# A change to a kernel

A Trainium2 kernel in raw Bass. Each change is traced through the code before it is run; then its result is given, and at the end why.

## The inputs

From the reference program:

~~~python
kernel_name = 'mk_gnn_ffn_d2_gnn_r8_ac5d8b'
~~~

The reference program's inputs, by name, type and shape:

~~~text
x: float32 [1250, 1024]
src: int32 [41250]
dst: int32 [41250]
edge_weight: float32 [41250]
L0_gnn_bias: float32 [1024]
L0_ffn_wg: float32 [1024, 8]
L0_ffn_w1: float32 [8, 1024, 512]
L0_ffn_b1: float32 [8, 512]
L0_ffn_w2: float32 [8, 512, 1024]
L0_ffn_b2: float32 [8, 1024]
L1_gnn_W: float32 [1024, 1024]
L1_gnn_b: float32 [1024]
L1_ffn_w1: float32 [4096, 1024]
L1_ffn_w2: float32 [1024, 4096]
~~~

## The kernel

This version passes the check below. Parts that the changes do not touch are left out, as marked.

~~~python
from contextlib import ExitStack
import concourse.bass as bass
from concourse import mybir
F32 = mybir.dt.float32
F16 = mybir.dt.float16
F8 = mybir.dt.float8e4
I32 = mybir.dt.int32
I16 = mybir.dt.int16
U32 = mybir.dt.uint32
ALU = mybir.AluOpType
ACT = mybir.ActivationFunctionType
AX = mybir.AxisListType
P = 128
N = 1250
D = 1024
NT = (N + P - 1) // P
LAST = N - (NT - 1) * P
NP = NT * P
KD = D // P
# ... lines 20 to 29 left out
FINAL = 1 + (E_EDGES + CAPW - 1) // CAPW
READY = [(P * (t + 1) + WB * WIN - 1) // (WB * WIN) - 1 for t in range(NT)]
NE = 8
# ... lines 33 to 36 left out
FH = 4096
# ... lines 38 to 42 left out
SW = 256.0
SH = 64.0
MAGIC = 12582912.0
TINY = 2.0 ** -9
LN_EPS = 1e-5
Q_EPS = 1e-5
class Steps:
    def __init__(self, eng, sem, base=0):
        self.eng, self.sem, self.base, self.n = eng, sem, base, 0
# ... lines 52 to 58 left out
def build_kernel(nc, x_in, src_in, dst_in, ew_in, bias0_in, wg_in, w1_in, b1_in, w2_in, b2_in,
                 gw_in, gb_in, f1_in, f2_in, out):
    ctx = ExitStack()
    with ctx:
        OFF_X = (nc.sbuf_base + 31) // 32 * 32
        OFF_MISC = OFF_X + NT * D * 4
        OFF_AT = OFF_MISC + 14336
        OFF_LN = OFF_AT + NT * NP * 3
        OFF_BIG = OFF_LN + 26624
        END = nc.sbuf_usable_end // 32 * 32
        OFF_HS = END - 2 * NT * D * 2
        cur = {"x": OFF_X, "misc": OFF_MISC, "ln": OFF_LN, "at": OFF_AT, "big": OFF_BIG}
        lim = {"x": OFF_MISC, "misc": OFF_AT, "at": OFF_LN, "ln": OFF_BIG, "big": END, "wide": OFF_HS, "late": OFF_LN,
               "route": OFF_HS}
        def sb(area, name, shape, dt):
            n = 1
            for d in shape[1:]:
                n *= d
            size = (n * (2 if dt == F16 else 1 if dt == F8 else 4) + 31) // 32 * 32
            off = cur[area]
            cur[area] = off + size
            assert cur[area] <= lim[area], (area, name, cur[area] - lim[area])
            return nc.alloc_sbuf_tensor_at(name, shape, dt, offset=off)
        def restart(area, off):
            cur[area] = off
        def sem(name):
            return ctx.enter_context(nc.semaphore(name))
# ... lines 86 to 90 left out
        ones32 = sb("misc", "ones32", [P, P], F32)
# ... lines 92 to 97 left out
        off_mv0 = cur["misc"]
        mv0 = sb("misc", "mv0", [P, NT, 2], F32)
        rstd0 = sb("misc", "rstd0", [P, NT], F32)
        off_colsum = cur["misc"]
# ... lines 102 to 105 left out
        abs_acc = sb("misc", "abs_acc", [P, 32], F32)
        sw = sb("misc", "sw", [P, 8], F32)
# ... lines 108 to 114 left out
        off_wg32 = cur["misc"]
        wg32 = sb("misc", "wg32", [P, KD, NE], F32)
        off_wgv = cur["misc"]
        wgv = sb("misc", "wgv", [P, KD, 4 * NE], F16)
        misc_mark = cur["misc"]
# ... lines 120 to 137 left out
        restart("ln", OFF_LN)
# ... lines 139 to 142 left out
        restart("ln", OFF_LN)
# ... lines 144 to 146 left out
        restart("ln", OFF_LN)
        gnat = sb("ln", "gnat", [P, 2, D], F32)
        gnh = sb("ln", "gnh", [P, 2, D], F16)
        at_h = sb("at", "at_h", [P, NT, NP], F16)
        at_l = sb("at", "at_l", [P, NT, NP], F8)
        wt_h = sb("big", "wt_h", [P, KD, D], F16)
        wt_l = sb("big", "wt_l", [P, KD, D], F16)
        abs_in = sb("big", "abs_in", [P, 2, 2048], F32)
        g_dst = sb("big", "g_dst", [P, 2, CAPW], I32)
        g_src = sb("big", "g_src", [P, 2, CAPW], I32)
        g_w = sb("big", "g_w", [P, 2, CAPW], F32)
        s_hi = sb("big", "s_hi", [P, CAPW], I32)
        s_lo = sb("big", "s_lo", [P, CAPW], I32)
        k_q = sb("big", "k_q", [P, CAPW], F32)
        k_v = sb("big", "k_v", [P, CAPW], F32)
        k_t = sb("big", "k_t", [P, CAPW], F32)
        k_z = sb("big", "k_z", [P, CAPW], F32)
        iota_f = sb("big", "iota_f", [P, CAPW], F32)
        tab = sb("big", "tab", [P, 2, 4, 2 * P], F16)
        iota_j = sb("big", "iota_j", [P, P, SLOTS], F16)
        big_mark = cur["big"]
        o_src = sb("big", "o_src", [P, 2, 2 * WB // SLOTS, P, SLOTS], F16)
        o_key = sb("big", "o_key", [P, 2, 2 * WB // SLOTS, 156, SLOTS], F16)
        v32 = sb("big", "v32", [P, KD, NE], F32)
        restart("big", big_mark)
        nat_i = sb("big", "nat_i", [P, 3, P + 1], I32)
        nat_h = sb("big", "nat_h", [P, 3, P + 2], F16)
        nat_e = sb("big", "nat_e", [P, 3, 2], F32)
        thr = sb("big", "thr", [P, NTH], F16)
        under = sb("big", "under", [P, 3, NTH], F16)
        edge = sb("big", "edge", [P, 3, NTH], F16)
        lt = sb("big", "lt", [P, 4, P], F32)
        inv = sb("big", "inv", [P, 3, P], F16)
        restart("big", OFF_BIG)
        wstage = sb("big", "wstage", [P, 4, 2048], F32)
        w1h = sb("big", "w1h", [P, KD, HID], F16)
# ... lines 183 to 194 stand in the diff
        scan_m = sb("route", "scan_m", [P, NE, 2 * NT], F32)
        iota_lo = sb("route", "iota_lo", [P, P, 2], F16)
        tok_f = sb("route", "tok_f", [P, 2 * NT], F32)
        valid_m = sb("route", "valid_m", [P, 2, NT, NE], F16)
        restart("ln", OFF_LN + 4 * D)
# ... lines 200 to 213 left out
        restart("ln", OFF_LN + 24 * D)
        rt = sb("ln", "rt", [P, 12, 2 * NT], F32)
        restart("big", OFF_HS)
        xs_all = sb("big", "xs_all", [P, NT, 2 * D], F16)
# ... lines 218 to 223 stand in the diff
        back_b = sb("big", "back_b", [P, D], F32)
        back = [back_a[:, 0, :], back_a[:, 1, :], back_a[:, 2, :], back_b[:, :]]
        restart("big", OFF_HS)
        hs_h = sb("big", "hs_h", [P, NT, D], F16)
        hs_l = sb("big", "hs_l", [P, NT, D], F16)
        cur["wide"] = OFF_LN
        w1q = sb("wide", "w1q", [P, KD // 2, FH, 2], F8)
        w2q = sb("wide", "w2q", [P, KF // 2, D, 2], F8)
        stage_mark = cur["wide"]
        fnat_a = sb("wide", "fnat_a", [P, 3, D], F32)
        restart("at", OFF_AT + NT * NP * 2)
# ... lines 235 to 238 left out
        restart("misc", off_wgv)
        sel = sb("misc", "sel", [P, NT, SEL], F16)
        restart("misc", off_wg32)
# ... lines 242 to 244 left out
        assert cur["misc"] <= off_wgv
        restart("misc", off_colsum)
        iota_s = sb("misc", "iota_s", [P, SEL], F16)
        restart("misc", off_mv0)
        real = sb("misc", "real", [P, 1], F32)
        restart("misc", misc_mark)
        gnl = sb("misc", "gnl", [P, 2, D], F16)
        restart("misc", misc_mark)
        fq = sb("misc", "fq", [P, 4, D], F8)
        restart("misc", misc_mark)
        xqt = sb("misc", "xqt", [P, 2, KD, P], F16)
        restart("wide", stage_mark)
        xn_f = sb("wide", "xn_f", [P, 2, D], F32)
        xq = sb("wide", "xq", [P, 2, D], F16)
        cur["late"] = OFF_AT
        hf = sb("late", "hf", [P, 2, FH], F32)
        restart("big", OFF_HS)
        hq = sb("big", "hq", [P, FH], F16)
        hqt = sb("big", "hqt", [P, 2, KF, P], F16)
        out_t = sb("big", "out_t", [P, 2, D], F32)
        ps = ctx.enter_context(nc.psum_tensor("ps", [P, 8, 512], F32))
# ... lines 266 to 308 left out
        s_absr = sem("s_absr")
        s_absinr = sem("s_absinr")
        s_abs = sem("s_abs")
# ... lines 312 to 325 left out
        s_wgv = sem("s_wgv")
# ... lines 327 to 333 stand in the diff
        s_mask = sem("s_mask")
# ... lines 335 to 347 left out
        s_g1 = sem("s_g1")
# ... lines 349 to 354 left out
        s_eout = [sem("s_eout0"), sem("s_eout1")]
# ... lines 356 to 362 stand in the diff
        s_deg = sem("s_deg")
# ... lines 364 to 369 left out
        s_swp = sem("s_swp")
        s_swm = sem("s_swm")
        s_swh = sem("s_swh")
# ... lines 373 to 378 left out
        s_atfix = sem("s_atfix")
# ... lines 380 to 400 left out
        R_GNN0, R_LIN1 = 0, NT
# ... lines 402 to 404 left out
        def moved(n):
            return n - R_LIN1 - FIRST
        def by_transfer(n):
            return n >= R_LIN1 + FIRST
        def parts(n, u):
            return xh[:, u, :], xl[:, u, :]
        def slot(n, u):
            return 1 if 2 <= n < R_LIN1 else u
# ... lines 413 to 415 left out
        def last_of(i, n, k=1):
# ... lines 417 to 422 stand in the diff
            if peeled < n:
# ... lines 424 to 437 left out
        def _(sp):
# ... lines 439 to 472 left out
            for i in range(NT):
                if i <= KD:
                    for u in range(2):
                        sp.wait_ge(s_abs, 2 * i + u + 1)
# ... lines 477 to 496 left out
            w1rows = gw_in.rearrange("(t p) d -> t p d", p=P)
# ... lines 498 to 513 stand in the diff
                        sp.wait_ge(s_wl, 4 * e + q + 1)
                        expert_piece(e + 1, q)
                for s in range(3):
                    u = (ep + s) % 2
                    sp.wait_ge(s_g2r, 3 + 6 * e + 2 * s + 2)
                    if s < 2:
                        sp.dma_start(expert_rows[e][s * P:s * P + SM[s], :], eo[0:SM[s], u, :]).then_inc(s_eout[u], 16)
# ... lines 521 to 528 stand in the diff
                    else:
                        rows, rest = expert_rows[e][s * P:s * P + 48, :], expert_rows[e][s * P + 48:CAP, :]
# ... lines 531 to 534 left out
                if not last_of(e, NE):
# ... lines 536 to 556 left out
            for i in range(NT):
                if by_transfer(R_LIN1 + i + 1) and i + 1 < NT:
                    rows_turned(R_LIN1 + i + 1)
                if i + 2 < NT and by_transfer(R_LIN1 + i + 2):
                    rows_out(R_LIN1 + i + 2)
# ... lines 562 to 573 left out
            sp.wait_ge(s_mmread, 2 + R_LIN1 + NT)
# ... lines 575 to 622 left out
        def _(pool):
# ... lines 624 to 649 left out
            g.memset(ones32[:, :], 1.0).then_inc(s_const, 1)
            pool.wait_ge(s_const, 5)
            g.affine_select(out=id32[:, :], in_=ones32[:, :], pattern=[[-1, P]], compare_op=ALU.is_equal,
# ... lines 653 to 661 left out
            more = pool.value_load(rounds_i[0:1, 0:1], min_val=1, max_val=FINAL)
            with pool.Fori(0, more) as r:
                gather(r + 1)
            for k in range(2):
                pool.wait_ge(s_gat[k], 48 * more + 48)
# ... lines 667 to 713 left out
            for u in range(2):
                pool.wait_ge(s_eout[u], 16 + 16 * 3 * NE // 2)
# ... lines 716 to 721 stand in the diff
                                        in_offset=bass.IndirectOffsetOnAxis(ap=slot_i[:, col:col + 1], axis=0)
                                        ).then_inc(s_back[n % 4], 16)
# ... lines 724 to 729 left out
        def _(pe):
            mm, tr = nc.tensor.matmul, nc.tensor.transpose
# ... lines 732 to 738 left out
            for shift in range(2):
                for k in range(2):
                    for a in range(3):
                        last = mm(ps[:, shift, 130 * k:130 * k + 130], edge[:, a, P * k + shift:P * k + shift + P],
# ... lines 743 to 746 left out
            mm(ps[0:1, 7, 0:2], flag16[:, 0:1], ones16[:, 0:2], start=True, stop=True).then_inc(s_flagp, 1)
# ... lines 748 to 755 left out
            def batch(r, b):
# ... lines 757 to 760 left out
                for w in range(WB):
                    bank, col = 2 * u + w // 4, w % 4 * P
                    for c in range(2):
                        one_src = o_src[:, u, (2 * w + c) // SLOTS, :, (2 * w + c) % SLOTS]
                        one_key = o_key[:, u, (2 * w + c) // SLOTS, :, (2 * w + c) % SLOTS]
                        last = mm(ps[:, bank, col:col + keys], one_src, one_key[:, 0:keys], start=(w % 4 == 0 and c == 0),
                                  stop=(w % 4 == 3 and c == 1 and b >= W_BATCHES), skip_group_check=True)
                        if b < W_BATCHES:
                            last = mm(ps[:, bank, col + NT * WIN:col + keys], one_src, one_key[:, keys:156], start=False,
                                      stop=(w % 4 == 3 and c == 1), skip_group_check=True)
                last.then_inc(s_batch, 1)
            def counts(r, t, part):
# ... lines 773 to 778 left out
                for old in (at_h, at_l):
                    for h in range(first * P, past * P, 512):
                        n = min(512, past * P - h)
                        mm(flat[:, h - first * P:h - first * P + n], id16[:, :], old[:, t, h:h + n],
                           start=(old is at_h), stop=False, skip_group_check=True)
                pe.wait_ge(s_bev, 2 + NB * r + READY[t] + 1)
                for k in range(first, past):
                    last = mm(flat[:, (k - first) * P:(k - first + 1) * P], st_c[:, k, dst], id16[:, :], start=False,
                              stop=(k % 4 == 3 or k == past - 1), skip_group_check=True)
                if part == 1 and t < KD:
                    pe.wait_ge(s_wg, 32)
                    for k in range(KD):
                        last = mm(flat[:, 512:512 + NE], st_w[:, k, dst], wg32[:, k, :], start=(k == 0), stop=(k == KD - 1))
                last.then_inc(s_piece, 1)
            def weights(r, t):
# ... lines 794 to 799 left out
                for old in (wt_h, wt_l):
                    for h in range(0, D, 512):
                        mm(flat[:, h:h + 512], id16[:, :], old[:, t, h:h + 512], start=(old is wt_h), stop=False,
                           skip_group_check=True)
                for k in range(KD):
                    last = mm(flat[:, k * P:(k + 1) * P], st_w[:, k, dst], id32[:, :], start=False, stop=(k % 4 == 3),
# ... lines 806 to 829 left out
            def kept_busy(n):
                for _ in range(n):
                    mm(ps[:, 0, :], id16[:, :], at_h[:, 0, 0:512], start=True, stop=True)
            def transposes(n, u):
# ... lines 834 to 840 left out
                if n in (R_GNN0, R_LIN1):
# ... lines 842 to 854 left out
            def weight_piece(n):
# ... lines 856 to 859 left out
                    last = tr(bank16(4 + n % 4)[:, k * P:(k + 1) * P], packed[:, k * P:(k + 1) * P], id16[:, :])
# ... lines 861 to 867 stand in the diff
                              start=(k == 0), stop=(k == NT - 1))
                if k == NT - 1:
                    last.then_inc(s_hsc, 1)
            def product(n, u, rh, rl):
                wait_turned(n)
                pe.wait_ge(s_mmread, n + 1)
# ... lines 874 to 879 stand in the diff
                        moved_rows(n - R_LIN1 - 1)
                    if n == R_LIN1 + NT - 1 and k in (2, 5):
                        weight_piece(k // 5)
                    if k == KD - 1 and n < R_LIN1:
                        logits_of(n, u)
                    for a, (lhs, rhs) in enumerate(((xth, rh), (xth, rl), (xtl, rh))):
                        for h in range(2):
                            last = mm(ps[:, 2 * u + h, :], lhs[:, u, k, :], rhs[:, k, h * 512:(h + 1) * 512],
# ... lines 888 to 894 left out
            def logits_of(i, u):
                b = 6 + group(i)
                at = 4 * NE * (i - GROUPS[group(i)][0])
                if i == 0:
                    pe.wait_ge(s_wgv, 2)
                    mm(ps[:, 7, 0:2 * KD * NE], ones32[:, :], wgb[:, :, :, :].rearrange("p a k e -> p (a k e)"),
# ... lines 901 to 903 left out
                for k in range(KD):
                    for a, lhs in enumerate((xth, xtl)):
                        last = mm(ps[:, b, at:at + 4 * NE], lhs[:, u, k, :], wgv[:, k, :],
# ... lines 907 to 914 left out
            mm(ps[:, 0, 0:2 * NT * NE], tri[:, :], masks, start=True, stop=True)
            mm(ps[:, 1, 0:2 * NT * NE], ones16[:, :], masks, start=True, stop=True).then_inc(s_cum, 1)
            pe.wait_ge(s_mmread, 2 + R_GNN0 + NT)
            for i in range(NT):
                for b in range(NT):
                    for a, t in enumerate((at_h, at_l)):
                        last = mm(ps[:, 3, i:i + 1], t[:, b, i * P:(i + 1) * P], ones16[:, 0:1],
# ... lines 922 to 924 left out
            for n in range(2 * NT):
                last = mm(ps[:, 2, 0:3 * NE], oh_lo[:, n // 2, :, n % 2], oh_hi2[:, n, :], start=(n == 0), stop=(n == 2 * NT - 1))
# ... lines 927 to 939 left out
            def w1_t(i):
                u = i % 2
                pe.wait_ge(s_gnh, i + 1)
                pe.wait_ge(s_wth, i + 1)
                for k in range(KD):
                    tr(bank16(4)[:, k * P:(k + 1) * P], gnh[:, u, k * P:(k + 1) * P], id16[:, :])
                pe.wait_ge(s_gnl, 2 + i + 1)
                pe.wait_ge(s_wtl, i + 1)
                for k in range(KD):
                    last = tr(bank16(5)[:, k * P:(k + 1) * P], gnl[:, u, k * P:(k + 1) * P], id16[:, :])
                last.then_inc(s_wtp, 1)
            def ranks():
                pe.wait_ge(s_cflag, 1)
                mm(ps[:, 3, 0:NT], tri[:, :], cflag[:, :], start=True, stop=True)
                mm(ps[:, 3, 16:16 + NT], ones16[:, :], cflag[:, :], start=True, stop=True).then_inc(s_crank, 1)
            def ranked(h, bank):
# ... lines 956 to 960 left out
                mm(rows, id16[:, LAST - 2:LAST - 2 + SEL], at_h[:, NT - 1, 512 * h:512 * h + n], start=True, stop=False)
                for b in range(NT):
                    last = mm(rows, sel[:, b, :], at_l[:, b, 512 * h:512 * h + n], start=False, stop=(b == NT - 1))
                last.then_inc(s_atc, 1)
            def expert(e, ep):
# ... lines 966 to 968 left out
                for hb in range(KH):
                    pe.wait_ge(s_g1r, 4 * e + hb + 1)
                    for k in range(KD):
                        for a, (lhs, rhs) in enumerate(((w1h, xdh), (w1h, xdl), (w1l, xdh))):
                            last = mm(ps[:, 6 + hb % 2, 0:CAP], lhs[:, k, hb * P:(hb + 1) * P], rhs[:, k, :],
                                      start=(k == 0 and a == 0), stop=(k == KD - 1 and a == 2))
                    last.then_inc(s_g1, 1)
                pe.wait_ge(s_wl, 4 * e + 4)
                for s in range(2):
                    m = SM[s]
                    for h in range(2):
                        if not last_of(e, NE) and 2 * s + h < 3:
                            gathered(e + 1, 2 * s + h)
                        pe.wait_ge(s_g2r, 6 * e + 2 * s + h + 1)
                        for k in range(KH):
# ... lines 984 to 986 left out
                            for a, (lhs, rhs) in enumerate(((hth, w2h), (hth, w2l), (htl, w2h))):
                                last = mm(ps[0:m, (2 * s + h) % 3, :], lhs[:, k, s * P:s * P + m],
                                          rhs[:, k, h * 512:(h + 1) * 512],
# ... lines 990 to 999 stand in the diff
                for k in range(KH):
                    for a, (lhs, rhs) in enumerate(((hth, w2h), (hth, w2l), (htl, w2h))):
                        for h in range(2):
                            last = mm(ps[64 * h:64 * h + m, 1 + h, :], lhs[:, k, 2 * P:2 * P + m],
                                      rhs[:, k, h * 512:(h + 1) * 512],
# ... lines 1005 to 1013 stand in the diff
                kept_busy(3)
# ... lines 1015 to 1020 left out
            normalised(R_LIN1, lambda i, u: product(R_LIN1 + i, u, gwt_h, gwt_l))
# ... lines 1022 to 1024 left out
            for i in range(NT):
# ... lines 1026 to 1028 left out
                for b in range(NT):
# ... lines 1030 to 1033 left out
                    for a, rhs in enumerate((hs_h, hs_l)):
                        for h in range(2):
                            last = mm(ps[:, 2 * u + h, :], at_h[:, b, i * P:(i + 1) * P], rhs[:, b, h * 512:(h + 1) * 512],
# ... lines 1037 to 1042 left out
            def ffn_in(i, u, first=False):
                pe.wait_ge(s_xqt, 16 * i + 16)
                for n in range(8):
# ... lines 1046 to 1049 left out
                    for k in range(KD):
                        last = mm(ps[:, n % 4, :], xqt[:, u, k, :], w1q[:, k // 2, n * 512:(n + 1) * 512, k % 2],
# ... lines 1052 to 1060 left out
            def ffn_out(i, u, turned=None, ahead=False):
# ... lines 1062 to 1066 left out
                for q in range(4):
# ... lines 1068 to 1074 left out
                    for k in range(8 * q, 8 * q + 8):
                        for h in range(2):
                            last = mm(ps[:, 4 + h, :], hqt[:, u, k, :], w2q[:, k // 2, h * 512:(h + 1) * 512, k % 2],
                                      start=(k == 0), stop=(k == KF - 1))
                last.then_inc(s_f2, 1)
            def last_out():
                for q in range(4):
# ... lines 1082 to 1084 left out
                    for k in range(8 * q, 8 * q + 8):
                        last = mm(ps[:, 0, :], hqt[:, 1, k, :], w2q[:, k // 2, 0:512, k % 2], start=(k == 0), stop=(k == KF - 1))
                last.then_inc(s_f2, 1)
                for k in range(KF):
                    last = mm(ps[:, 1, :], hqt[:, 1, k, :], w2q[:, k // 2, 512:D, k % 2], start=(k == 0), stop=(k == KF - 1))
# ... lines 1090 to 1105 left out
        def _(act):
            cp = nc.scalar.activation
            act.sem_inc(s_bev, 2)
            act.sem_inc(s_absr, 1)
            act.sem_inc(s_abs, 2)
# ... lines 1111 to 1115 left out
            def packed(r, k):
# ... lines 1117 to 1119 left out
                cp(pk[:, k, 2, :], g_w[:, k, :], ACT.Copy, scale=SW).then_inc(s_pka, 1)
# ... lines 1121 to 1123 left out
                cp(pk[:, k, 1, :], s_lo[:, :], ACT.Copy).then_inc(s_pka, 1)
            def distance(k):
                cp(k_q[:, :], g_dst[:, k, :], ACT.Square, bias=w_mid[:, k:k + 1]).then_inc(s_pka, 1)
            def second_table(r):
                act.wait_ge(s_piece, 1 + PLACES * r + 2)
                cp(tab[:, 1, :, :].rearrange("p a (w c) -> p a w c", c=2),
                   bank16(piece(1).start).rearrange("p (a c w) -> p a w c", a=4, c=2), ACT.Copy).then_inc(s_pd, 1)
            def batch(r, b):
# ... lines 1132 to 1140 left out
                if b < W_BATCHES:
                    top = sums[:, :, NT * WIN:(NT + KD) * WIN].rearrange("p w (k j) -> p k w j", j=WIN)
                    done = cp(st_w[:, :, ring(b)].rearrange("p k (w j) -> p k w j", j=WIN), top, ACT.Copy)
                done.then_inc(s_bev, 1)
            def abs_rows(e, j):
                act.wait_ge(s_absinr, 16 * (2 * e + j) + 16)
                hold(act)
                cp(abs_e[:, :], abs_e[:, :], ACT.Abs, accum_out=abs_acc[:, bass.ds(2 * e + j + 2, 1)]).then_inc(s_absr, 1)
            def abs_piece(m, u):
                act.wait_ge(s_absin[u], 8 * m - 8 * u + 16)
                hold(act)
                cp(abs_in[:, u, :], abs_in[:, u, :], ACT.Abs, accum_out=abs_acc[:, (16 + m) % 32:(16 + m) % 32 + 1]).then_inc(s_abs, 1)
            def counts(r, t, part):
# ... lines 1154 to 1157 left out
                cp(at_h[:, t, first * P:past * P], flat[:, 0:(past - first) * P], ACT.Copy).then_inc(s_pa, 1)
            def weights(r, t):
                pos = place(t, 1)
                act.wait_ge(s_piece, 1 + PLACES * r + pos + 1)
                cp(wt_h[:, t, :], ps[:, piece(pos), :].rearrange("p b c -> p (b c)"), ACT.Copy).then_inc(s_pa, 1)
            act.wait_ge(s_nil, 1)
            for old in (wt_h, wt_l):
                cp(old[:, :, :].rearrange("p t d -> p (t d)").bitcast(F32), zero[:, 0:1].to_broadcast([P, KD * D // 2]),
                   ACT.Copy).then_inc(s_zero, 1)
            act.wait_ge(s_nil, 2)
            act.wait_ge(s_iota, 7)
            for t in range(NT):
                last = cp(at_h[:, t, t * P:(t + 1) * P], id16[:, :], ACT.Copy)
            last.then_inc(s_loops, 1)
            cp(x[:, NT - 1, :], zero[:, 0:1].to_broadcast([P, D]), ACT.Copy).then_inc(s_loops, 1)
            act.wait_ge(s_rows, 1)
            with act.Fori(0, act.value_load(rounds_i[0:1, 0:1], min_val=1, max_val=FINAL)) as r:
                act.wait_ge(s_idx, r + 1)
                for k in range(2):
                    cp(seen[:, k, :], iota_f[:, :], ACT.Square, bias=far[:, k:k + 1]).then_inc(s_sq, 1)
# ... lines 1178 to 1196 left out
            def high(n, u):
                act.wait_ge(s_xn, n + 1)
                cp(parts(n, u)[0], xn[:, slot(n, u), :], ACT.Copy, scale=SX).then_inc(s_xh, 1)
            def y_high(i):
                act.wait_ge(s_yn, i + 1)
                cp(xs_all[:, i, 0:D], xn[:, 0, :], ACT.Copy, scale=SX).then_inc(s_yh, 1)
            def copy_high(n, u):
                act.wait_ge(s_th, turned(n) + 1)
                cp(xth[:, u, :, :].rearrange("p k c -> p (k c)"), bank16(4), ACT.Copy).then_inc(s_xth, 1)
# ... lines 1206 to 1210 left out
            def normalised(r, body):
# ... lines 1212 to 1215 left out
                if r == R_LIN1:
                    high(r + 1, 1)
                for i in range(NT):
# ... lines 1219 to 1227 left out
                    if turn and r == R_LIN1 and i > 0:
# ... lines 1229 to 1240 left out
            cp(rt[:, 1, 0:NT], rt[:, 0, 0:NT], ACT.Exp).then_inc(s_ex, 1)
            y_high(NT - 1)
            b1s = b1c[:, :, :].rearrange("p e h -> p (e h)")
            def split_high(e, q):
                act.wait_ge(s_wst[q], 16 * e + 16)
                w = w1h[:, 4 * q:4 * q + 4, :] if q < 2 else w2h[:, 2 * q - 4:2 * q - 2, :]
                cp(w.rearrange("p k h -> p (k h)"), wstage[:, q, :], ACT.Copy, scale=SW).then_inc(s_wh, 1)
            def gathered(e):
                for s in range(3):
                    m = SM[s]
                    act.wait_ge(s_gth, 3 * e + s + 1)
                    cp(xdh[:, :, s * P:s * P + m], bank16(4).rearrange("p (k c) -> p k c", k=KD)[:, :, 0:m],
# ... lines 1253 to 1268 stand in the diff
                    if hb == 0:
                        act.wait_ge(s_g2, 6 * e + 1)
                    cp(ht32[:, hb % 2, :], ps[:, 6 + hb % 2, 0:CAP], ACT.Relu, bias=b1s[:, bass.ds(4 * e + hb, 1)],
# ... lines 1272 to 1294 stand in the diff
            act.wait_ge(s_xstore, 16 * NT)
            act.wait_ge(s_small, 1)
            gathered(0)
            for q in range(2, 4):
                split_high(0, q)
            pairs(act, expert, NE)
            def h_high(i, u):
                act.wait_ge(s_mmread, 2 + R_LIN1 + i + 1)
                flat = hs_h[:, :, :].rearrange("p t d -> p (t d)")
                cp(flat[:, bass.ds(i * D, D)], h32[:, :], ACT.Copy, scale=dinv[:, 1, bass.ds(i, 1)]).then_inc(s_hsh, 1)
# ... lines 1305 to 1308 left out
            cp(at_h[spare, NT - 1, 0:1024], ps[spare, 6:8, :].rearrange("p b c -> p (b c)"), ACT.Copy).then_inc(s_atfix, 1)
            cp(at_h[spare, NT - 1, 1024:NP], ps[spare, 3, 0:NP - 1024], ACT.Copy).then_inc(s_atfix, 1)
            act.wait_ge(s_dinv2, 2)
            normalised(R_LIN1, h_high)
            act.wait_ge(s_mm, 1 + R_LIN1 + NT)
            for n in range(64):
# ... lines 1315 to 1318 left out
                if n < 32:
                    rows = blocks.rearrange("p (c z a b) -> p c a z b", c=KD // 2, a=2, b=2)
                    for a in range(2):
                        at = 256 * (n // 2) + P * a + 64 * (n % 2)
                        last = cp(w1q[:, :, at:at + 64, :], rows[:, :, a], ACT.Sign, saturate=False)
                    last.then_inc(s_fc, 1)
                else:
                    b, o = (n - 32) // 8, (n - 32) % 8
                    cp(w2p[:, 4 * b:4 * b + 4, 2 * P * o:2 * P * (o + 1)], blocks.rearrange("p (c z) -> p c z", c=KD // 2),
                       ACT.Sign, saturate=False).then_inc(s_fc, 1)
            def hidden_t(q, last):
                act.wait_ge(s_ht, 4 * last + q + 1)
                cp(hqt[:, last, 8 * q:8 * q + 8, :].rearrange("p k c -> p (k c)"), bank16(7 - q % 2), ACT.Copy).then_inc(s_hc, 1)
            def ffn_in(i):
                act.wait_ge(s_hq, i + 1)
                for n in range(8):
                    act.wait_ge(s_f1, 8 * i + n + 1)
                    cp(hf[:, i % 2, n * 512:(n + 1) * 512], ps[:, n % 4, :], ACT.Gelu, scale=fs[:, i % 2, 3:4]).then_inc(s_ge, 1)
# ... lines 1337 to 1348 left out
        def _(dve):
            v = nc.vector
            steps = Steps(dve, s_dv)
            def do(ins):
                steps.inc(ins)
                steps.wait()
# ... lines 1355 to 1360 left out
            dve.sem_inc(s_gnl, 2)
# ... lines 1362 to 1386 left out
            def first_edges(shift):
# ... lines 1388 to 1392 left out
                do(v.tensor_reduce(flag[:, 0:2], lt[:, 2 * shift:2 * shift + 2, :], AX.X, ALU.add))
# ... lines 1394 to 1403 left out
            do(v.tensor_reduce(flag[:, 6:7], inv[:, :, :].rearrange("p a c -> p (a c)"), AX.X, ALU.max))
            do(v.tensor_reduce(flag[:, 0:1], flag[:, 4:7], AX.X, ALU.add))
# ... lines 1406 to 1613 left out
            def gate_terms(g):
# ... lines 1615 to 1626 left out
                do(v.scalar_tensor_tensor(out=lg[:, t0:t1, 0, :], in0=lg[:, t0:t1, 1, :], scalar=1.0 / (SX * SW),
# ... lines 1628 to 1642 left out
            def gnn0(i, u):
                dve.wait_ge(s_biased, i + 1)
                dve.wait_ge(s_mm, 1 + R_GNN0 + i + 1)
                v.scalar_tensor_tensor(out=x[:, i, :], in0=pair_banks(u), scalar=1.0 / (SX * SW), in1=x[:, i, :],
                                       op0=ALU.mult, op1=ALU.add).then_inc(s_mmread, 1)
                dve.wait_ge(s_mmread, 2 + R_GNN0 + i + 1)
                statistics(10 + i if last_of(i, NT, 3) else 3 + 2 * i, i)
                if not last_of(i, NT, 3):
                    statistics(4 + 2 * i, i + 3, mv0)
                elif i == NT - 2:
                    small_weights()
                    do(v.reciprocal(std0[:, :], rstd0[:, :]))
# ... lines 1655 to 1681 left out
            do(v.tensor_reduce(rt[:, 2, :], loc3[:, :, :], AX.X, ALU.add))
# ... lines 1683 to 1705 left out
            do(v.reciprocal(gates[:, 0, :], rt[:, 10, 0:NT]))
# ... lines 1707 to 1713 left out
            def split_low(e, q):
                dve.wait_ge(s_wh, 4 * e + q + 1)
                hi, lo = (w1h, w1l) if q < 2 else (w2h, w2l)
                part = slice(4 * q, 4 * q + 4) if q < 2 else slice(2 * q - 4, 2 * q - 2)
                flat = "p k h -> p (k h)"
                v.scalar_tensor_tensor(out=lo[:, part, :].rearrange(flat), in0=wstage[:, q, :], scalar=SW,
                                       in1=hi[:, part, :].rearrange(flat), op0=ALU.mult, op1=ALU.subtract).then_inc(s_wl, 1)
# ... lines 1721 to 1725 left out
            def result_rows(e, ep, s, h):
# ... lines 1727 to 1734 left out
                v.scalar_tensor_tensor(out=eo[rows, u, cols], in0=ps[rows, (2 * s + h) % 3, :], scalar=1.0 / (SH * SW),
                                       in1=b2b[rows, cols], op0=ALU.mult, op1=ALU.add).then_inc(s_g2r, 1)
            def w1_low(i):
# ... lines 1738 to 1754 stand in the diff
                do(v.tensor_tensor_scan(crank[:, 1, :], ones32[:, 0:NT], crank[:, 0, :], 0.0, ALU.mult, ALU.add))
                do(v.tensor_tensor(crank[:, 2, :], crank[:, 1, :], crank[:, 0, :], ALU.subtract))
# ... lines 1757 to 1759 left out
                do(v.tensor_scalar(crank[:, 2, :], crank[:, 1, :], -1.0, None, ALU.add))
                dve.wait_ge(s_const, 16)
# ... lines 1762 to 1786 stand in the diff
            def low_rows(b):
                one = bass.ds(b, 1)
                v.tensor_reduce(cmax[:, one], at_h[:, one, :], AX.X, ALU.max).then_inc(s_cmax, 1)
            def expert(e, ep):
                if last_of(e, NE):
                    last_expert(e, ep)
                    return
                for hb in range(KH):
                    dve.wait_ge(s_hh, 4 * e + hb + 1)
                    v.tensor_tensor(htl[:, hb, :], ht32[:, hb % 2, :], hth[:, hb, :], ALU.subtract).then_inc(s_hl, 1)
                more = not last_of(e, NE)
                if more:
# ... lines 1799 to 1802 left out
                if more:
                    gathered(e + 1, 2)
                result_rows(e, ep, 0, 1)
                if more:
                    split_low(e + 1, 0)
                result_rows(e, ep, 1, 0)
                result_rows(e, ep, 1, 1)
                if more:
# ... lines 1811 to 1823 stand in the diff
            dve.wait_ge(s_xstore, 16 * NT)
            dve.wait_ge(s_asked, 1)
            split_low(0, 0)
            gathered(0, 0)
            split_low(0, 1)
            gathered(0, 1)
            gathered(0, 2)
            for q in range(2, 4):
                split_low(0, q)
            dve.wait_ge(s_deg, 1)
            v.tensor_copy(dinv[:, 1, :], ps[:, 3, 0:NT]).then_inc(s_degp, 1)
            dve.wait_ge(s_dinv, 1)
# ... lines 1836 to 1841 stand in the diff
                if k == 1:
                    dve.wait_ge(s_mix, 2 * i + 1)
# ... lines 1844 to 1854 left out
            def weight_piece(n):
# ... lines 1856 to 1859 left out
                v.tensor_scalar(fq[:, n % 4, :], fnat[n % NF], sw[:, 4 + m:5 + m], None, ALU.mult,
# ... lines 1861 to 1865 left out
            norm(R_LIN1, 0, 0)
            mixed(1, 1)
            low(R_LIN1, 0)
            mixed_statistics(1)
            copy_low(R_LIN1, 0)
            norm(R_LIN1, 1, 1)
            low(R_LIN1 + 1, 1)
            mixed(2, 0)
# ... lines 1874 to 1881 stand in the diff
                    rest_of_row(i - 1)
                if i + 3 < NT:
                    mixed(i + 3, 0)
                if i + 2 < NT:
                    low(R_LIN1 + i + 2, u)
                if 0 < i < NT - 1 and not by_transfer(R_LIN1 + i + 1):
                    dve.wait_ge(s_mm, R_LIN1 + i + 1)
                    copy_low(R_LIN1 + i + 1, 1 - u)
# ... lines 1890 to 1896 left out
                dve.wait_ge(s_mm, 1 + R_LIN1 + i + 1)
                v.scalar_tensor_tensor(out=h32[:, :], in0=pair_banks(u), scalar=1.0 / (SX * SW), in1=bias_b[:, :],
# ... lines 1899 to 1916 left out
            def quantise(i, u):
# ... lines 1918 to 1921 left out
                dq(v.tensor_reduce(fs[:, u, 0:1], xn_f[:, u, :], AX.X, ALU.max, apply_absolute_value=True))
                dq(v.tensor_scalar(fs[:, u, 1:2], fs[:, u, 0:1], Q_EPS, 1.0 / 127.0, ALU.max, ALU.mult))
                v.tensor_tensor(fs[:, u, 3:4], fs[:, u, 1:2], sw[:, 2:3], ALU.mult)
                dq(v.reciprocal(fs[:, u, 2:3], fs[:, u, 1:2]))
# ... lines 1926 to 1929 left out
            def quantise_hidden(i, u):
                qsteps.at(10 * i + 5 if last_of(i, NT) else 10 * i + 10)
                for n in range(8):
                    dve.wait_ge(s_ge, 4 + 8 * i + n + 1)
                    last = v.tensor_reduce(hm[:, u, n:n + 1], hf[:, u, n * 512:(n + 1) * 512], AX.X, ALU.max,
                                           apply_absolute_value=True)
                dq(last)
                dq(v.tensor_reduce(fs[:, u, 8:9], hm[:, u, :], AX.X, ALU.max))
                dq(v.tensor_scalar(fs[:, u, 9:10], fs[:, u, 8:9], Q_EPS, 1.0 / 127.0, ALU.max, ALU.mult))
                v.tensor_tensor(fs[:, u, 11:12], fs[:, u, 9:10], sw[:, 3:4], ALU.mult)
                dq(v.reciprocal(fs[:, u, 10:11], fs[:, u, 9:10]))
# ... lines 1941 to 1943 left out
                elif i > 1:
# ... lines 1945 to 1951 left out
            def ffn(i, u):
                quantise_hidden(i + 1, 1 - u)
                if not last_of(i, NT, 3):
# ... lines 1955 to 1993 left out
~~~

## The check

Each version is built for the chip and then run in the instruction-level simulator with its race detector on. The run must end, and the outputs must be finite and agree with the reference within bounds. A version can fail by a data race, a semaphore race, a deadlock, NaN or inf, wrong values, a read of memory that it has not written, or a refusal by the build. The simulator fills memory that was never written with NaN and refuses most reads of bytes that still belong to an earlier tile.

## Change 1, to the kernel above

~~~diff
--- before.py
+++ after.py
@@ -183,12 +183,12 @@
         w1l = sb("big", "w1l", [P, KD, HID], F16)
         w2h = sb("big", "w2h", [P, KH, D], F16)
         w2l = sb("big", "w2l", [P, KH, D], F16)
+        abs_e = sb("big", "abs_e", [P, 2048], F32)
         xdh = sb("big", "xdh", [P, KD, CAP], F16)
         xdl = sb("big", "xdl", [P, KD, CAP], F16)
         hth = sb("big", "hth", [P, KH, CAP], F16)
         htl = sb("big", "htl", [P, KH, CAP], F16)
         ht32 = sb("big", "ht32", [P, 2, CAP], F32)
-        abs_e = sb("big", "abs_e", [P, 2048], F32)
         cur["route"] = OFF_BIG + 49152
         logits = sb("route", "logits", [P, NT, NE], F32)
         wgb = sb("route", "wgb", [P, 2, KD, NE], F32)
@@ -218,6 +218,9 @@
         restart("big", OFF_BIG)
         gwt_h = sb("big", "gwt_h", [P, KD, D], F16)
         gwt_l = sb("big", "gwt_l", [P, KD, D], F16)
+        rows_mark = cur["big"]
+        gnat_w = sb("big", "gnat_w", [P, 4, D], F32)
+        restart("big", rows_mark)
         h32 = sb("big", "h32", [P, D], F32)
         back_a = sb("big", "back_a", [P, 3, D], F32)
         restart("big", END - 4 * D)
@@ -327,7 +330,6 @@
         s_sums = sem("s_sums")
         s_colsum = sem("s_colsum")
         s_lg = sem("s_lg")
-        s_lgr = sem("s_lgr")
         s_yn = sem("s_yn")
         s_yh = sem("s_yh")
         s_yl = sem("s_yl")
@@ -356,7 +358,7 @@
         s_eoh = [sem("s_eoh0"), sem("s_eoh1")]
         s_back = [sem(f"s_back{i}") for i in range(4)]
         s_mix = sem("s_mix")
-        s_gn = [sem("s_gn0"), sem("s_gn1")]
+        s_gn = [sem(f"s_gn{i}") for i in range(4)]
         s_gnh, s_gnl = sem("s_gnh"), sem("s_gnl")
         s_wtp = sem("s_wtp")
         s_wth, s_wtl = sem("s_wth"), sem("s_wtl")
@@ -417,6 +419,8 @@
             return isinstance(i, int) and i >= n - k
         def hold(eng):
             eng.sem_inc(s_held, 1)
+        def linear_rows(i):
+            return gnat_w[:, i - 2, :] if 2 <= i < 6 else gnat[:, i % 2, :]
         def pieces_of(i):
             return range(2 + 7 * i, min(9 + 7 * i, 64))
         def pairs(eng, body, n=NT, peeled=2):
@@ -498,16 +502,18 @@
             def w1_rows(i):
                 if i < 2:
                     sp.wait_ge(s_gtl, 3 * NE)
+                elif i < 6:
+                    sp.wait_ge(s_g1, 4 * NE)
                 else:
-                    sp.wait_ge(s_gnl, 2 + i - 1)
-                sp.dma_start(gnat[:, i % 2, :], w1rows[i]).then_inc(s_gn[i % 2], 16)
+                    sp.wait_ge(s_gnl, 2 + i - 3)
+                sp.dma_start(linear_rows(i), w1rows[i]).then_inc(s_gn[i % 4], 16)
             def abs_rows(e, j):
                 sp.wait_ge(s_absr, 2 * e + j + 1)
                 sp.dma_start(abs_e[:, :], f1_rest[e, j]).then_inc(s_absinr, 16)
             def expert(e, ep):
                 if last_of(e, NE):
-                    w1_rows(2)
-                    w1_rows(3)
+                    for i in range(2, 6):
+                        w1_rows(i)
                 else:
                     abs_rows(e, 0)
                     for q in range(4):
@@ -521,8 +527,7 @@
                         if s == 1 and not last_of(e, NE):
                             abs_rows(e, 1)
                         if last_of(e, NE):
-                            w1_rows(4 + 2 * s)
-                            w1_rows(5 + 2 * s)
+                            w1_rows(6 + s)
                         if s == 1 and isinstance(e, int) and e == NE - 2:
                             w1_rows(0)
                             w1_rows(1)
@@ -716,6 +721,8 @@
                 pool.wait_ge(s_eoh[u], 16 + 48 * NE // 2)
             for n in range(2 * NT):
                 col = (n % 2) * NT + n // 2
+                if n < 3:
+                    pool.wait_ge(s_gnl, 2 + n + 4)
                 if n >= 4:
                     pool.wait_ge(s_mix, n - 3)
                 pool.indirect_dma_start(out=back[n % 4], out_offset=None, in_=eo_d[:, :],
@@ -861,7 +868,7 @@
                 last.then_inc(s_ft, 1)
             def moved_rows(k):
                 if k == 0:
-                    pe.wait_ge(s_atfix, 2)
+                    pe.wait_ge(s_swh, 1)
                 pe.wait_ge(s_hsh, k + 1)
                 for h in range(2):
                     last = mm(ps[LAST - 2:LAST - 2 + SEL, 6 + h, :], sel[:, k, :], hs_h[:, k, h * 512:(h + 1) * 512],
@@ -874,6 +881,10 @@
                 for k in range(KD):
                     if k == 3 and n not in (R_LIN1 - 1, R_LIN1 + NT - 1) and not by_transfer(n + 1):
                         transposes(n + 1, 1 - u)
+                    if n == R_LIN1 + 3 and k == 4:
+                        pe.wait_ge(s_atfix, 2)
+                        pe.wait_ge(s_swp, 1)
+                        mm(ps[:, 7, 0:2], ones32[:, :], sw[:, 0:2], start=True, stop=True).then_inc(s_swm, 1)
                     if n == R_LIN1 + 4 and k >= 4:
                         moved_rows(k - 4)
                     if n > R_LIN1 + 4 and k == 4:
@@ -990,10 +1001,9 @@
                                           start=(k == 0 and a == 0), stop=(k == KH - 1 and a == 2))
                         last.then_inc(s_g2, 1)
                         if last_of(e, NE):
-                            w1_t(2 * s + h)
+                            if 2 * s + h < 2:
+                                w1_t(2 * s + h)
                             if s == 0 and h == 0:
-                                pe.wait_ge(s_swp, 1)
-                                mm(ps[:, 3, 32:34], ones32[:, :], sw[:, 0:2], start=True, stop=True).then_inc(s_swm, 1)
                                 ranks()
                 m = SM[2]
                 pe.wait_ge(s_g2r, 6 * e + 6)
@@ -1005,9 +1015,9 @@
                                       start=(k == 0 and a == 0), stop=(k == KH - 1 and a == 2))
                 last.then_inc(s_g2, 2)
                 if last_of(e, NE):
-                    for i in range(4, KD):
+                    for i in range(2, KD):
                         w1_t(i)
-                        if i < KD - 1:
+                        if 4 <= i < KD - 1:
                             ranked(i - 4, (6, 7, 3)[i - 4])
             for s in range(3):
                 gathered(0, s)
@@ -1253,16 +1263,14 @@
                        ACT.Copy).then_inc(s_gch, 1)
             def w1_high(i):
                 u = i % 2
-                act.wait_ge(s_gn[u], 16 * (i // 2) + 16)
+                act.wait_ge(s_gn[i % 4], 16 * (i // 4) + 16)
                 act.wait_ge(s_wtp, i + 1)
-                cp(gnh[:, u, :], gnat[:, u, :], ACT.Copy, scale=SW).then_inc(s_gnh, 1)
+                cp(gnh[:, u, :], linear_rows(i), ACT.Copy, scale=SW).then_inc(s_gnh, 1)
             def w1_part(i):
                 act.wait_ge(s_wl, 4 * NE)
                 act.wait_ge(s_wtp, 2 + i + 1)
                 cp(gwt_h[:, :, i * P:(i + 1) * P], bank16(4).rearrange("p (k c) -> p k c", k=KD), ACT.Copy).then_inc(s_wth, 1)
             def expert(e, ep):
-                if last_of(e, NE):
-                    w1_high(0)
                 for hb in range(KH):
                     act.wait_ge(s_g1, 4 * e + hb + 1)
                     act.wait_ge(s_hl, 4 * e + hb + 1)
@@ -1272,23 +1280,28 @@
                        scale=SH / (SX * SW)).then_inc(s_g1r, 1)
                     act.wait_ge(s_g1r, 2 + 4 * e + hb + 1)
                     cp(hth[:, hb, :], ht32[:, hb % 2, :], ACT.Copy).then_inc(s_hh, 1)
-                    if last_of(e, NE) and hb == 0:
-                        w1_high(1)
+                    if last_of(e, NE):
+                        if hb < 2:
+                            split_high(e, 2 + hb)
+                        else:
+                            w1_high(hb - 2)
                 if last_of(e, NE):
                     w1_part(0)
                     for i in range(2, KD):
                         w1_high(i)
                         w1_part(i - 1)
                     w1_part(KD - 1)
+                    abs_rows(e - 1, 1)
                 else:
                     gathered(e + 1)
                     for q in range(2):
                         split_high(e + 1, q)
                     abs_rows(e, 0)
                     act.wait_ge(s_g2, 1 + 6 * e + 6)
-                    for q in range(2, 4):
-                        split_high(e + 1, q)
-                    abs_rows(e, 1)
+                    if not last_of(e, NE, 2):
+                        for q in range(2, 4):
+                            split_high(e + 1, q)
+                        abs_rows(e, 1)
             for q in range(2):
                 split_high(0, q)
             act.wait_ge(s_toki, 1)
@@ -1738,17 +1751,12 @@
                 u = i % 2
                 dve.wait_ge(s_gnh, i + 1)
                 dve.wait_ge(s_wtp, i + 1)
-                v.scalar_tensor_tensor(out=gnl[:, u, :], in0=gnat[:, u, :], scalar=SW, in1=gnh[:, u, :],
+                v.scalar_tensor_tensor(out=gnl[:, u, :], in0=linear_rows(i), scalar=SW, in1=gnh[:, u, :],
                                        op0=ALU.mult, op1=ALU.subtract).then_inc(s_gnl, 1)
             def w1_part(i):
                 dve.wait_ge(s_wtp, 2 + i + 1)
                 v.tensor_copy(gwt_l[:, :, i * P:(i + 1) * P], bank16(5).rearrange("p (k c) -> p k c", k=KD)).then_inc(s_wtl, 1)
             def ranks():
-                dve.wait_ge(s_swm, 1)
-                do(v.tensor_scalar(sw[:, 2:4], ps[:, 3, 32:34], 1.0 / (D * FH), Q_EPS, ALU.mult, ALU.max))
-                do(v.tensor_scalar(sw[:, 6:8], sw[:, 2:4], 1.0 / TINY, None, ALU.mult))
-                v.reciprocal(sw[:, 4:6], sw[:, 6:8]).then_inc(s_swh, 1)
-                dve.wait_ge(s_swh, 1)
                 dve.wait_ge(s_crank, 1)
                 dve.wait_ge(s_cflag, 1)
                 do(v.tensor_copy(crank[:, 0, :], ps[:, 3, 16:16 + NT]))
@@ -1762,25 +1770,24 @@
                 v.tensor_tensor(sel[:, :, :], iota_s[:, :].unsqueeze(1).to_broadcast([P, NT, SEL]),
                                 crank[:, 2, :].unsqueeze(2).to_broadcast([P, NT, SEL]), ALU.is_equal).then_inc(s_sel, 1)
             def last_expert(e, ep):
-                dve.wait_ge(s_abs, 2 + 18)
-                dve.wait_ge(s_absr, 1 + 2 * (NE - 1))
-                v.tensor_reduce(sw[:, 0:2], abs_acc[:, :].rearrange("p (m n) -> p m n", m=2), AX.X, ALU.add).then_inc(s_swp, 1)
-                w1_low(0)
                 for hb in range(KH):
                     dve.wait_ge(s_hh, 4 * e + hb + 1)
                     v.tensor_tensor(htl[:, hb, :], ht32[:, hb % 2, :], hth[:, hb, :], ALU.subtract).then_inc(s_hl, 1)
-                    if hb == 0:
-                        w1_low(1)
+                    if hb < 2:
+                        split_low(e, 2 + hb)
+                    else:
+                        w1_low(hb - 2)
                 dve.wait_ge(s_b2, 16 * e + 16)
                 for n in range(4):
                     result_rows(e, ep, n // 2, n % 2)
-                    w1_part(n)
-                    w1_low(2 + n)
+                    if n < 2:
+                        w1_part(n)
+                        w1_low(2 + n)
                     if n == 1:
                         ranks()
                 result_rows(e, ep, 2, 0)
                 result_rows(e, ep, 2, 1)
-                for i in range(4, KD):
+                for i in range(2, KD):
                     w1_part(i)
                     if i + 2 < KD:
                         w1_low(i + 2)
@@ -1811,13 +1818,11 @@
                     split_low(e + 1, 1)
                 result_rows(e, ep, 2, 0)
                 result_rows(e, ep, 2, 1)
-                if more:
+                if not last_of(e, NE, 2):
                     for q in range(2, 4):
                         split_low(e + 1, q)
                 low_rows(e)
                 if isinstance(e, int):
-                    for b in range(NE - 1, NT):
-                        low_rows(b)
                     dve.wait_ge(s_cmax, NT)
                     v.tensor_scalar(cflag[:, :], cmax[:, :], EXACT, None, ALU.is_ge).then_inc(s_cflag, 1)
             dve.wait_ge(s_toki, 1)
@@ -1836,6 +1841,8 @@
             v.tensor_scalar(dinv[:, 1, :], dinv[:, 0, :], SH, None, ALU.mult).then_inc(s_dinv2, 1)
             v.tensor_scalar(dinv[:, 2, :], dinv[:, 0, :], 1.0 / SH, None, ALU.mult).then_inc(s_dinv2, 1)
             dve.wait_ge(s_dinv2, 2)
+            for b in range(NE - 1, NT):
+                low_rows(b)
             pairs(dve, expert, NE)
             def mixed(i, k):
                 dve.wait_ge(s_back[2 * (i % 2) + k], 16 * (i // 2) + 16)
@@ -1874,8 +1881,17 @@
             mixed(2, 1)
             mixed_statistics(2)
             copy_low(R_LIN1 + 1, 1)
+            dve.wait_ge(s_abs, 2 + 18)
+            dve.wait_ge(s_absr, 1 + 2 * (NE - 1))
+            v.tensor_reduce(sw[:, 0:2], abs_acc[:, :].rearrange("p (m n) -> p m n", m=2), AX.X, ALU.add).then_inc(s_swp, 1)
             for i in range(NT):
                 u = i % 2
+                if i == 4:
+                    dve.wait_ge(s_swm, 1)
+                    do(v.tensor_scalar(sw[:, 2:4], ps[:, 7, 0:2], 1.0 / (D * FH), Q_EPS, ALU.mult, ALU.max))
+                    do(v.tensor_scalar(sw[:, 6:8], sw[:, 2:4], 1.0 / TINY, None, ALU.mult))
+                    v.reciprocal(sw[:, 4:6], sw[:, 6:8]).then_inc(s_swh, 1)
+                    dve.wait_ge(s_swh, 1)
                 if i + 2 < NT:
                     norm(R_LIN1, i + 2, u)
                 if i > 0:
~~~

### Trace

**Step 1. Hunks in order.**
- `abs_e` moves from behind `ht32` to behind `w2l`, so `xdh`..`ht32` shift by 8192 bytes.
- `gnat_w` [P,4,D] F32 is laid over `h32` and `back_a`, behind `gwt_l`.
- `s_lgr` goes; `s_gn` becomes four semaphores; `linear_rows` sends rows 2..5 to `gnat_w` and the others to `gnat`.
- SP: `w1_rows` gets new waits; rows 2..5 are issued at the start of the last expert, rows 6 and 7 after its stores.
- Pool: gathers n<3 wait on `s_gnl`.
- PE: the `sw` sum moves from bank 3 to bank 7, in `product(R_LIN1 + 3)`; the `w1_t` calls are rearranged; `moved_rows(0)` waits `s_swh`.
- ACT: the last expert's `split_high` 2 and 3, and `abs_rows(e - 1, 1)`, move into the last expert; `w1_high(0)` and `w1_high(1)` move behind hb 2 and 3.
- DVE: the matching `split_low`, `w1_low` and `w1_part` moves; `sw` arithmetic at i == 4; `low_rows(7..9)` before the experts.

**Step 2. Bytes of `gnat_w`.** `wstage` takes 32768 bytes from OFF_BIG. With HID = 512 (four 128-blocks), `w1h` and `w1l` take 32768..49152. `gwt_h` and `gwt_l` fill 0..32768, so `gnat_w` covers exactly `w1h` and `w1l`. Their last reader is the first product of expert 7, and `sp.wait_ge(s_g1, 4 * NE)` waits for its fourth block. The low split reads `w1h` before that product. The memory overlay is ordered.

**Step 3. Do `h32` and `back_a` overwrite rows early?** `h32` lies on row 2, `back[0..2]` on rows 3, 4, 5. Gather n waits `s_gnl >= n + 6`; the base is 2 from `dve.sem_inc(s_gnl, 2)`, so n=0 needs four lows (rows 0..3), n=1 five, n=2 six. `w1_low` itself waits on `s_gnh`, so ACT's read is covered too. `h32` is written by DVE after its wait for `s_mm`, and PE has by then waited in `w1_t(2)` for the `s_gnl` of `w1_low(2)`. No overlap in time.

**Step 4. The moved `abs_e`.** It now spans 65536..73728. The late user is `abs_rows(6, 1)` on ACT, after `w1_part(KD - 1)`. Could `hs_h` or `hs_l` land there first? `hs_h` comes later from ACT; DVE's loop, which follows `dve.wait_ge(s_absr, 1 + 2 * (NE - 1))`, comes after the 14th abs, 1+14 = 15. Beside `xs_all` and `hs_l`, which end at END as it does, `back_b` now meets only the old expert buffers, which the `s_eout`/`s_eoh` waits put behind. The order against the `xs_all` stores lies in lines left out; the old place was inside the same `xs_all` range.

**Step 5. Deferred w2 split.** ACT in expert 6 still does `act.wait_ge(s_g2, 1 + 6 * e + 6)`, so expert 6 has read `w2h` before `split_high(7, 2)` writes it. `split_low(7, 2)` waits `s_wh >= 31`, given by ACT at hb 0. `s_wl` reaches 32 at hb 1, and PE waits `s_wl >= 32` before its second product. `gwt_h` over `wstage` waits `s_wl >= 4 * NE`; `gwt_l` follows on DVE. The order of increments (q 0,1,2,3) is kept.

**Step 6. Deadlock in the last expert?** PE: n=0, `w1_t(0)` (needs `w1_high(0)`, `w1_low(0)` from hb 2), `ranks`, n=1, `w1_t(1)` (needs `w1_part(0)` on both engines). DVE at n=1 needs `s_wtp` 4 from `w1_t(1)` and `gnh` 4 from `w1_high(3)`; ACT reaches that after `w1_part(1)`. DVE then runs the remaining results without another transpose, and PE's `w1_t(2)` follows the last matmuls. SP's row 6 waits `gnl` 5 (low 2, at n=0) and row 7 `gnl` 6 (low 3, at n=1). All are reachable; no cycle.

**Step 7. Bank 7 sum.** PE waits `s_atfix` 2 (ACT has read banks 6, 7 and 3) and `s_swp`, then writes columns 0:2 with `start=True`. DVE at i == 4 waits `s_swm`, reads, and raises `s_swh`; `moved_rows(0)` in product R_LIN1+4 waits for it before reusing banks 6 and 7. DVE reaches i == 4 after reading product R_LIN1+3, so the wait can be met. `ones32` and `sw` are both fp32 in SBUF. This is sound.

**Step 8. `low_rows`.** Experts 0..6 give seven increments and b = 7..9 give three, so `s_cmax` reaches NT = 10 before `cflag`. Nothing disagrees.

**Step 9. The four `s_gn` semaphores: can one wait be met by two transfers?** Rows 0 and 4 share `s_gn[0]`, rows 1 and 5 `s_gn[1]`, 2 and 6 `s_gn[2]`, 3 and 7 `s_gn[3]`. ACT waits `s_gn[i % 4] >= 16 * (i // 4) + 16`, so row 0 waits 16.
- Row 6 is issued after `s_gnl >= 5`: `w1_low(2)` is past, hence `w1_high(2)` had its 16. Row 7 is the same with row 3.
- Row 4 is issued after `s_g1 >= 32` only. What does that prove about row 0? PE's block hb=3 waits `s_g1r >= 4*7+4 = 32`. `act.wait_ge(s_g1r, 2 + 4 * e + hb + 1)` shows a base of 2, so 30 relus suffice: expert 7, hb=1.
- ACT's order is hb 0, `split_high(7, 2)`, hb 1, `split_high(7, 3)`, hb 2, then `w1_high(0)`, the first wait on `s_gn[0]`. So `s_g1` can be 32 before ACT has waited for row 0.

**Step 10. Does anything else order row 0 before row 4?** Row 0 is issued by SP in expert 6 after `s_gtl`. The printed SP lines between contain waits on `s_g2r`, none on `s_gn`. Both transfers are on the SP queue, but the Trainium skill's DMA page says completion is not FIFO per issuing engine, and that two DMAs in flight sharing one semaphore can fill each other's count. Thus the 16 of `act.wait_ge(s_gn[0], 16)` may be made of row 4's increments while row 0 has not fully landed. Row 5 against row 1 is the same, with `w1_high(1)` behind hb 3. The old code had `s_gnl` between consecutive uses of each semaphore; that wait now guards only rows 6 and 7. Lines 531 to 534 and 536 onward of SP are not shown and could hold another wait.

**Step 11. Remaining places.** `s_lgr` has no user in the printed lines. `gnat` rows 6 and 7 replace rows 0 and 1 after lows 2 and 3, which is late enough.

**Step 12. Weighing.** Memory overlays, banks and waits elsewhere close. The fault is in `s_gn[0]` and `s_gn[1]`: two transfers can be outstanding on one semaphore while ACT waits for the first. In time row 0 will almost surely have landed, so values would agree; a detector working on order, however, should report increments of row 4 not ordered with the wait for row 0. The forecast is a semaphore race, with a pass as the alternative if an unprinted wait orders them.

Verdict before the run: it fails with a semaphore race (chance of passing: 27 in 100).

### Result

The version failed with a semaphore race.

~~~text
SemaphoreRace: SP (I-520) increments semaphore 201:s_gn0 from 16 to 32 and is not ordered after Activation (I-8325)'s wait for it >= 16, which can be met by SP (I-506) (incremented it to 16) and also by this update: on hardware the wait may pass after either.
~~~

## Trying a fix

Steps 9 and 10 found this fault: SP's I-506 is likely row 0 and I-520 row 4, both on `s_gn0`, and I-8325 is the wait for 16 in `w1_high(0)`. Row 4 must follow that wait; row 5 must likewise follow `w1_high(1)`.

~~~diff
--- before.py
+++ after.py
@@ -505,4 +505,6 @@
                 elif i < 6:
                     sp.wait_ge(s_g1, 4 * NE)
+                    if i >= 4:
+                        sp.wait_ge(s_gnh, i - 3)
                 else:
                     sp.wait_ge(s_gnl, 2 + i - 3)
~~~

ACT raises `s_gnh` to 1 and 2 only after its waits for rows 0 and 1, so both shared semaphores are ordered without new ones. Those copies need rows from expert 6 and the hidden blocks, nothing SP issues after row 3, so no cycle appears. `s_g1` still guards the overlay. The remaining risk is a second fault hidden behind this one, perhaps around the moved `abs_e` or in an unprinted line. Chance of passing: 77 in 100.

The patched version passed the check.

The check finds no race once rows 4 and 5 wait for `s_gnh`; the patched version was not run on a chip. This cures the fault with real order. The try says that row 4 must follow ACT's wait, which is stricter than the rule: a wait on SP for `s_gn[0]` at 16 before row 4, and for `s_gn[1]` at 16 before row 5, would order them as well (untried). The patch gives up issuing those two transfers before ACT has copied rows 0 and 1. SP's first store of the last expert gains no new dependency, since it waits for `result_rows`, which DVE runs after `w1_low(1)`, and that already waits for `s_gnh` at 2. Six semaphores, indexed by `i % 6` in `w1_rows` and `w1_high`, would be another place if two more were free, untried; the count still free is not printed.

## Why change 1 failed

The deciding rule is in the message and the Trainium skill's DMA page: two DMAs in flight on one semaphore can fill each other's count, as their engines finish independently. Before the change, row i waited for `s_gnl` at `2 + i - 1`, the low split of row i - 2, which followed ACT's wait for that row. After the change, row 4 waits only for `s_g1`, which shows that its buffer is free and not that row 0 has landed or that ACT's wait for it has passed. Rows 0 and 4 are the first two transfers on `s_gn[0]`, so they are the message's increments to 16 and to 32. A chip could therefore read part of `gnat` before row 0 has landed (not run).

The trace in hindsight. Steps 9 and 10 decided it and hold: the 30 relus are 28 of experts 0 to 6 and two of expert 7. Step 4 guessed that "the old place was inside the same `xs_all` range" and that `back_b` "now meets only the old expert buffers": `CAP` and `OFF_HS` as bytes are not printed. Step 10 left open whether unprinted SP lines add a wait; the result settles that none orders the pair it reports. Rows 1 and 5, the second pair named, are not in the message; the patched version orders them too.

To carry over. When prefetch depth grows and two DMA transfers share a semaphore, check that the second is issued after the consumer's wait for the first or after the full count of the first, not merely after its buffer is free.
